# A change to a kernel

A Trainium2 kernel in raw Bass. Each change is traced through the code before it is run; then its result is given, and at the end why.

## The inputs

The reference program's inputs, by name, type and shape:

~~~text
r_dense_features: float32 [2048, 128]
ids: int32 [2048, 26]
tbl_0: float32 [1000, 128]
tbl_1: float32 [1000, 128]
tbl_2: float32 [1000, 128]
tbl_3: float32 [125000, 128]
tbl_4: float32 [1250, 128]
tbl_5: float32 [1000, 128]
tbl_6: float32 [1000, 128]
tbl_7: float32 [12500, 128]
tbl_8: float32 [1000, 128]
tbl_9: float32 [1250, 128]
tbl_10: float32 [12500, 128]
tbl_11: float32 [1000, 128]
tbl_12: float32 [1250, 128]
tbl_13: float32 [1250, 128]
tbl_14: float32 [12500, 128]
tbl_15: float32 [12500, 128]
tbl_16: float32 [1250, 128]
tbl_17: float32 [12500, 128]
tbl_18: float32 [1000, 128]
tbl_19: float32 [1000, 128]
tbl_20: float32 [1250, 128]
tbl_21: float32 [12500, 128]
tbl_22: float32 [12500, 128]
tbl_23: float32 [12500, 128]
tbl_24: float32 [1250, 128]
tbl_25: float32 [1250, 128]
W_top1: float32 [607, 512]
b_top1: float32 [512]
W_top2: float32 [512, 256]
b_top2: float32 [256]
W_top3: float32 [256, 1]
~~~

## The kernel

This version passes the check below. Parts that the changes do not touch are left out, as marked.

~~~python
import concourse.bass as bass
from concourse import mybir
from contextlib import ExitStack
BATCH = 2048
EMBED = 128
VOCAB = [1000, 1000, 1000, 125000, 1250, 1000, 1000, 12500, 1000, 1250, 12500, 1000, 1250,
         1250, 12500, 12500, 1250, 12500, 1000, 1000, 1250, 12500, 12500, 12500, 1250, 1250]
SPARSE = len(VOCAB)
FEATURES = SPARSE + 1
PAIRS = FEATURES * (FEATURES - 1) // 2
HIDDEN1, HIDDEN2 = 512, 256
ONE_HOT = 9
ROWS = 1000
ROW_PARTS = 125
ROW_CHUNKS = ROWS // ROW_PARTS
ONE_HOT_TABLES = [f for f, v in enumerate(VOCAB) if v == ROWS][:ONE_HOT]
GATHER_TABLES = [f for f in range(SPARSE) if f not in ONE_HOT_TABLES]
GATHERED = len(GATHER_TABLES)
SLOTS = 1 + GATHERED
FEATURE_ORDER = [0] + [1 + f for f in GATHER_TABLES] + [1 + f for f in ONE_HOT_TABLES]
TILE = 128
SLAB_TILES = 2
SLAB = TILE * SLAB_TILES
SLABS = BATCH // SLAB
GROUP = 4
RIGHT = FEATURES - 1
BLOCK = GROUP * FEATURES
BLOCK_COLS = GROUP * RIGHT
QUARTER = TILE // GROUP
GROUPS = SLAB_TILES * QUARTER
REACH = FEATURES // 2
PAIR_ROWS = [(RIGHT + 1) * f + k - 1 for f in range(FEATURES - 1) for k in range(1, REACH + 1)]
PAIR_ROWS += list(range(REACH, RIGHT))
PAIR_CHUNK = 9 * REACH
PAIR_CHUNKS = PAIRS // PAIR_CHUNK
def triu_index(a, b):
    return a * FEATURES - a * (a + 1) // 2 + b - a - 1
def pair_weights_order():
    order = []
    for row in PAIR_ROWS:
        a, b = FEATURE_ORDER[row // RIGHT], FEATURE_ORDER[row % RIGHT + 1]
        order.append(triu_index(min(a, b), max(a, b)))
    return order
LOOKUP_BANKS, GRAM_BANKS, MLP_BANKS = 3, 3, 2
PER_BANK = 4
HOT_FILLS = ONE_HOT
TILE_FILLS = -(-SLOTS // PER_BANK)
FIRST_GATHERS = (TILE_FILLS - 1) * PER_BANK - 1
REST_GATHERS = GATHERED - FIRST_GATHERS
LOOKUP_FILLS = HOT_FILLS + SLAB_TILES * TILE_FILLS
GRAM_TILE_FILLS = QUARTER // 4
GRAM_FILLS = SLAB_TILES * GRAM_TILE_FILLS
MLP_FILLS = HIDDEN1 // 128 + HIDDEN2 // 128 + 1
HOT_BUFFERS = 2
HALF = ROW_CHUNKS // 2
ID_PARTS = [(0, 5), (5, ONE_HOT)]
IDS_AT_A_TIME = max(b - a for a, b in ID_PARTS)
H1_BUFFERS = 2
RAW_BUFFERS = 4
FIRST, LAST = (0, 0), (0, SLABS - 1)
def is_first(slab):
    return isinstance(slab[0], int) and sum(slab) == 0
def is_last(slab):
    return isinstance(slab[0], int) and slab == LAST
def later(slab, n):
    return slab[0], slab[1] + n
def total(slab, per, n=0):
    base = slab[1] * per + n
    return base if isinstance(slab[0], int) else slab[0] * per + base
def tile_fill(h, b):
    return HOT_FILLS + h * TILE_FILLS + b
def by_vector(fill):
    return fill >= HOT_FILLS and (fill - HOT_FILLS) % TILE_FILLS % 2 == 0
def emptied(fill, vector):
    return sum(by_vector(i) == vector for i in range(fill + 1))
def previous_user(fill, fills, banks):
    if fill >= banks:
        return 0, fill - banks
    return 1, max(i for i in range(fills) if i % banks == fill % banks)
def build(nc, dense, ids, hot_ids, tables, w_inter, w_dense, w2, unit_columns, out):
    f32, f32r, i32 = mybir.dt.float32, mybir.dt.float32r, mybir.dt.int32
    f16 = mybir.dt.float16
    ALU, ACT = mybir.AluOpType, mybir.ActivationFunctionType
    H1C, H2C = HIDDEN1 // 128, HIDDEN2 // 128
    with ExitStack() as ctx:
        def sb(name, shape, dt):
            return ctx.enter_context(nc.sbuf_tensor(name, shape, dt))
        def sem(name):
            return ctx.enter_context(nc.semaphore(name))
# ... lines 90 to 92 left out
        emb = sb("emb", [EMBED, SLAB_TILES, TILE, FEATURES], f32)
# ... lines 94 to 96 left out
        hot = [sb(f"hot{t}", [128, ROW_CHUNKS, SLAB], f32r) for t in range(HOT_BUFFERS)]
        table_high = [sb(f"table_high{t}", [ROW_PARTS, ROW_CHUNKS * EMBED], f32r) for t in range(ONE_HOT)]
        table_low = [sb(f"table_low{t}", [ROW_PARTS, ROW_CHUNKS * EMBED], f32r) for t in range(ONE_HOT)]
        stage = sb("stage", [128, BLOCK_COLS * GROUPS], f32)
        stage_v = stage[:, :].rearrange("p (c h q) -> p c h q", c=BLOCK_COLS, h=SLAB_TILES)
        raw_cols = ROW_CHUNKS * EMBED
        raw = [stage[0:ROW_PARTS, (t % RAW_BUFFERS) * raw_cols:(t % RAW_BUFFERS + 1) * raw_cols]
               for t in range(ONE_HOT)]
        w1p_at, w2_at = RAW_BUFFERS * raw_cols, RAW_BUFFERS * raw_cols + PAIR_CHUNKS * HIDDEN1
        assert w2_at + H1C * HIDDEN2 <= BLOCK_COLS * GROUPS
        w1p = stage[0:PAIR_CHUNK, w1p_at:w2_at]
        w2r = stage[:, w2_at:w2_at + H1C * HIDDEN2]
        dense_high = sb("dense_high", [EMBED, GROUP, SLAB_TILES, QUARTER], f32r)
        dense_low = sb("dense_low", [EMBED, GROUP, SLAB_TILES, QUARTER], f32r)
# ... lines 111 to 129 left out
        scratch = nc.dram_tensor("pair_products", (FEATURES * RIGHT, SLAB), f32, kind="Internal").ap()
        lookup = [ctx.enter_context(nc.psum_tensor(f"lookup{i}", [128, 512], f32)) for i in range(LOOKUP_BANKS)]
        gram = [ctx.enter_context(nc.psum_tensor(f"gram{i}", [128, 512], f32)) for i in range(GRAM_BANKS)]
        mlp = [ctx.enter_context(nc.psum_tensor(f"mlp{i}", [128, 512], f32)) for i in range(MLP_BANKS)]
        idx_loaded = [sem(f"idx_loaded{h}") for h in range(SLAB_TILES)]
        dense_loaded = [sem(f"dense_loaded{h}") for h in range(SLAB_TILES)]
        first_gathered = [sem(f"first_gathered{h}") for h in range(SLAB_TILES)]
        rest_gathered = [sem(f"rest_gathered{h}") for h in range(SLAB_TILES)]
        raw_loaded = [sem(f"raw_loaded{t}") for t in range(ONE_HOT)]
        w1p_loaded = sem("w1p_loaded")
        w1p_high_split = sem("w1p_high_split")
# ... lines 141 to 145 left out
        w2_loaded = sem("w2_loaded")
# ... lines 147 to 155 left out
        low_split = sem("low_split")
        hot_made = sem("hot_made")
        first_half_used = sem("first_half_used")
        lookup_filled = sem("lookup_filled")
# ... lines 160 to 174 left out
        STORES = GROUP
        def mlp_bank(slab, fill):
            return (lookup + gram + mlp)[fill] if is_last(slab) else mlp[fill % MLP_BANKS]
        def copy_lookup(copy, fill):
            bank = lookup[fill % LOOKUP_BANKS]
            if fill < HOT_FILLS:
                return copy(emb[:, :, :, SLOTS + fill:SLOTS + fill + 1].rearrange("p h s f -> p (h s f)"),
                            bank[:, 0:SLAB])
            h, b = divmod(fill - HOT_FILLS, TILE_FILLS)
            n = min(PER_BANK, SLOTS - b * PER_BANK)
            return copy(emb[:, h, :, b * PER_BANK:b * PER_BANK + n].rearrange("p s f -> p f s"),
                        bank[:, 0:n * TILE].rearrange("p (f s) -> p f s", f=n))
        block = ctx.enter_context(nc.Block())
        @block.sync
        def _(sp):
            def load_ids(slab, h):
                sp.wait_ge(first_gathered[h], total(slab, 16 * FIRST_GATHERS))
                sp.wait_ge(rest_gathered[h], total(slab, 16 * REST_GATHERS))
                sp.dma_start(idx[h][:, :], ids[bass.ds(total(slab, SLAB, h * TILE), TILE), :]).then_inc(idx_loaded[h], 16)
            def load_dense(slab, h):
                if not is_first(slab):
                    sp.wait_ge(lookup_filled, total(later(slab, -1), LOOKUP_FILLS, tile_fill(h + 1, 0)))
                sp.dma_start(rows[h][:, 0:EMBED],
                             dense[bass.ds(total(slab, SLAB, h * TILE), TILE), :]).then_inc(dense_loaded[h], 16)
            def load_hot_ids(slab, part):
                if not (is_first(slab) and part == 0):
                    sp.wait_ge(hot_ids_converted, total(slab, 2, part))
                lo, hi = ID_PARTS[part]
                sp.dma_start(hot_ids_i[:, 0:hi - lo, :],
                             hot_ids[lo:hi, bass.ds(total(slab, SLAB), SLAB)].partition_broadcast(128)
                             ).then_inc(hot_ids_loaded, 16)
            def load_table(t):
                sp.dma_start(raw[t], tables[ONE_HOT_TABLES[t]].rearrange("(p k) d -> p (k d)", k=ROW_CHUNKS)
                             ).then_inc(raw_loaded[t], 16)
# ... lines 209 to 215 left out
            def bounce(slab):
                if is_last(slab):
                    sp.wait_ge(gram_emptied, total(slab, GRAM_FILLS, GRAM_TILE_FILLS))
                    store_products([0])
                    sp.wait_ge(gram_emptied, total(slab, GRAM_FILLS, GRAM_FILLS))
                    store_products([1])
                else:
                    sp.wait_ge(gram_emptied, total(slab, GRAM_FILLS, GRAM_FILLS))
                    store_products([0, 1])
                stored = 2 * STORES if is_last(slab) else STORES
                sp.wait_ge(products_stored, total(slab, 16 * STORES, 16 * stored))
                per = PAIR_CHUNK // REACH
                for c in range(PAIR_CHUNKS):
                    n = min(per, FEATURES - 1 - c * per)
                    src = bass.AP(scratch.tensor, (RIGHT + 1) * c * per * SLAB,
                                  [[(RIGHT + 1) * SLAB, n], [SLAB, REACH], [1, SLAB]])
                    sp.dma_start(inter[0:n * REACH, c, :], src).then_inc(inter_loaded[c], 16)
                sp.dma_start(inter[PAIR_CHUNK - REACH:PAIR_CHUNK, PAIR_CHUNKS - 1, :],
                             scratch[REACH:RIGHT, :]).then_inc(inter_loaded[PAIR_CHUNKS - 1], 16)
            def slab_steps(slab):
                if not is_last(slab):
                    load_hot_ids(later(slab, 1), 0)
                    for h in range(SLAB_TILES):
                        load_ids(later(slab, 1), h)
                        load_dense(later(slab, 1), h)
                    load_hot_ids(later(slab, 1), 1)
                bounce(slab)
            sp.dma_start(idx[0][:, :], ids[0:TILE, :]).then_inc(idx_loaded[0], 16)
            load_hot_ids(FIRST, 0)
            load_table(0)
            load_table(1)
            sp.dma_start(idx[1][:, :], ids[TILE:2 * TILE, :]).then_inc(idx_loaded[1], 16)
            load_dense(FIRST, 0)
            load_table(2)
            load_hot_ids(FIRST, 1)
            load_table(3)
            sp.dma_start(w1p.rearrange("p (c n) -> p c n", c=PAIR_CHUNKS),
                         w_inter.rearrange("(c p) n -> p c n", p=PAIR_CHUNK)).then_inc(w1p_loaded, 16)
            sp.dma_start(w2r.rearrange("p (c n) -> p c n", c=H1C),
                         w2.rearrange("(c p) n -> p c n", p=128)).then_inc(w2_loaded, 16)
            for t in range(RAW_BUFFERS, ONE_HOT):
                sp.wait_ge(low_split, t - RAW_BUFFERS + 1)
                load_table(t)
            load_dense(FIRST, 1)
            sp.dma_start(w1d.rearrange("p (c n) -> p c n", c=2),
                         w_dense.rearrange("(c p) n -> p c n", p=EMBED)).then_inc(w1d_loaded, 16)
            sp.dma_start(columns[:, :], unit_columns).then_inc(columns_loaded, 16)
            slab_steps(FIRST)
            with sp.Fori(0, SLABS - 2) as i:
                slab_steps((i, 1))
            slab_steps(LAST)
            sp.wait_ge(mlp_emptied, SLABS * MLP_FILLS)
            sp.dma_start(out, y[:, :]).then_inc(y_stored, 16)
            sp.wait_ge(y_stored, 16)
        @block.gpsimd
        def _(pool):
            def gather_tile(slab, h):
                pool.wait_ge(idx_loaded[h], total(slab, 16, 16))
                if not is_first(slab):
                    pool.wait_ge(lookup_filled, total(later(slab, -1), LOOKUP_FILLS, tile_fill(h + 1, 0)))
                pool.nop(nofuse=True)
                for n, f in enumerate(GATHER_TABLES):
                    nc.gpsimd.indirect_dma_start(
                        rows[h][:, (1 + n) * EMBED:(2 + n) * EMBED], None, tables[f],
                        bass.IndirectOffsetOnAxis(idx[h][:, f:f + 1], axis=0)).then_inc(
                        first_gathered[h] if n < FIRST_GATHERS else rest_gathered[h], 16)
            nc.gpsimd.iota(first_row[:, :], pattern=[[1, 1]], base=0, channel_multiplier=ROW_CHUNKS,
                           allow_small_or_imprecise_dtypes=True).then_inc(first_row_made, 1)
            nc.gpsimd.memset(ident[:, :], 0.0).then_inc(ident_zeroed, 1)
            pool.wait_ge(ident_zeroed, 1)
            nc.gpsimd.affine_select(out=ident[:, :], in_=ident[:, :], compare_op=ALU.not_equal, fill=1.0,
                                    base=0, pattern=[[-1, 128]], channel_multiplier=1).then_inc(ident_made, 1)
            for h in range(SLAB_TILES):
                gather_tile(FIRST, h)
            with pool.Fori(0, SLABS - 1) as i:
                for h in range(SLAB_TILES):
                    gather_tile((i, 1), h)
        @block.scalar
        def _(act):
            def mlp_evacuate(slab, fill):
                act.wait_ge(mlp_filled, total(slab, MLP_FILLS, fill + 1))
                bank = mlp_bank(slab, fill)
                if fill < H1C:
                    if fill >= H1_BUFFERS:
                        act.wait_ge(h1_split, total(slab, H1C, fill - H1_BUFFERS + 1))
                    ins = nc.scalar.activation(h1[:, fill % H1_BUFFERS, :], bank[:, 0:SLAB], ACT.Relu, bias=b1s[:, fill:fill + 1])
                elif fill < H1C + H2C:
                    m = fill - H1C
                    ins = nc.scalar.activation(h2[:, m, :], bank[:, 0:SLAB], ACT.Relu, bias=b2s[:, m:m + 1])
                else:
                    ins = nc.scalar.copy(y[:, bass.ds(total(slab, SLAB_TILES), SLAB_TILES)], bank[:, 0:SLAB_TILES])
                ins.then_inc(mlp_emptied, 1)
            def empty(slab, *fills):
                for fill in fills:
                    if not by_vector(fill):
                        act.wait_ge(lookup_filled, total(slab, LOOKUP_FILLS, fill + 1))
                        copy_lookup(nc.scalar.copy, fill).then_inc(scalar_emptied, 1)
            def empty_tile(slab, h, *banks):
                empty(slab, *(tile_fill(h, b) for b in banks))
            def gram_evacuate(slab, h):
                for b in range(GRAM_TILE_FILLS):
                    fill = h * GRAM_TILE_FILLS + b
                    act.wait_ge(gram_filled, total(slab, GRAM_FILLS, fill + 1))
                    src = gram[fill % GRAM_BANKS][0:BLOCK, 0:4 * BLOCK_COLS].rearrange("p (q c) -> p q c", q=4)
                    dst = stage_v[0:BLOCK, :, h, 4 * b:4 * b + 4].rearrange("p c q -> p q c")
                    nc.scalar.copy(dst, src).then_inc(gram_emptied, 1)
            def split_high(t):
                act.wait_ge(raw_loaded[t], 16)
                nc.scalar.copy(table_high[t][:, :], raw[t]).then_inc(high_split, 1)
            def slab_steps(slab):
                def mlp_of_previous(*fills):
                    if not is_first(slab):
                        for fill in fills:
                            mlp_evacuate(later(slab, -1), fill)
                for t in range(ONE_HOT):
                    empty(slab, t)
                    if is_first(slab) and t + LOOKUP_BANKS < ONE_HOT:
                        split_high(t + LOOKUP_BANKS)
                    elif is_first(slab) and t == ONE_HOT - LOOKUP_BANKS:
                        act.wait_ge(w1p_loaded, 16)
                        nc.scalar.copy(w1p_high[:, :], w1p).then_inc(w1p_high_split, 1)
                    elif is_first(slab) and t == ONE_HOT - LOOKUP_BANKS + 1:
                        act.wait_ge(w2_loaded, 16)
                        nc.scalar.copy(w2_high[:, :], w2r).then_inc(w2_high_split, 1)
                if is_first(slab):
                    act.wait_ge(columns_loaded, 16)
                if is_last(slab):
                    empty_tile(slab, 0, *range(TILE_FILLS))
                    mlp_of_previous(0)
                else:
                    empty_tile(slab, 0, 0, 1)
                    mlp_of_previous(0)
                    empty_tile(slab, 0, 2)
                    mlp_of_previous(1)
                    empty_tile(slab, 0, *range(3, TILE_FILLS))
                    mlp_of_previous(2)
                if is_first(slab):
                    act.wait_ge(low_split, ONE_HOT)
                    act.wait_ge(w1p_low_split, 1)
                    act.wait_ge(w2_low_split, 1)
                else:
                    act.wait_ge(products_stored, total(slab, 16 * STORES))
                gram_evacuate(slab, 0)
                if is_last(slab):
                    empty_tile(slab, 1, *range(TILE_FILLS))
                    gram_evacuate(slab, 1)
                    mlp_of_previous(*range(1, MLP_FILLS))
                else:
                    mlp_of_previous(3)
                    empty_tile(slab, 1, *range(3))
                    mlp_of_previous(4)
                    empty_tile(slab, 1, *range(3, TILE_FILLS))
                    mlp_of_previous(5)
                    gram_evacuate(slab, 1)
                    mlp_of_previous(6)
            for t in range(LOOKUP_BANKS):
# ... lines 372 to 379 left out
        def _(dve):
            def empty(slab, *fills):
                for fill in fills:
                    if by_vector(fill):
                        dve.wait_ge(lookup_filled, total(slab, LOOKUP_FILLS, fill + 1))
                        if fill in (tile_fill(0, 0), tile_fill(1, 0)) and not is_first(slab):
                            dve.wait_ge(dense_copied, total(slab, 1))
                        copy_lookup(nc.vector.tensor_copy, fill).then_inc(vector_emptied, 1)
            def empty_tile(slab, h, *banks):
                empty(slab, *(tile_fill(h, b) for b in banks))
            def convert_hot_ids(slab, part):
                dve.wait_ge(hot_ids_loaded, total(slab, 2 * 16, 16 * (part + 1)))
                if not is_first(slab):
                    dve.wait_ge(hot_made, total(slab, 2 * ONE_HOT))
                lo, hi = ID_PARTS[part]
                nc.vector.tensor_scalar(hot_ids_h[:, lo:hi, :], hot_ids_i[:, 0:hi - lo, :], first_row[:, 0:1], None,
                                        ALU.subtract).then_inc(hot_ids_converted, 1)
                dve.wait_ge(hot_ids_converted, total(slab, 2, part + 1))
            def make_hot(slab, t):
                for k in range(ROW_CHUNKS):
                    back, n = (0, t - HOT_BUFFERS + 1) if t >= HOT_BUFFERS else (1, ONE_HOT + t - HOT_BUFFERS + 1)
                    if not (back and is_first(slab)):
                        if k == 0:
                            dve.wait_ge(first_half_used, total(later(slab, -back), ONE_HOT, n))
                        if k == HALF:
                            dve.wait_ge(lookup_filled, total(later(slab, -back), LOOKUP_FILLS, n))
                    last = nc.vector.tensor_scalar(hot[t % HOT_BUFFERS][:, k, :], hot_ids_h[:, t, :],
                                                   float(k), None, ALU.is_equal)
                    if k % HALF == HALF - 1:
                        last.then_inc(hot_made, 1)
            def split_low(t):
                dve.wait_ge(high_split, t + 1)
                nc.vector.tensor_tensor(table_low[t][:, :], raw[t], table_high[t][:, :], ALU.subtract).then_inc(low_split, 1)
            def split_w1d():
                dve.wait_ge(w1d_loaded, 16)
                nc.vector.tensor_tensor(w1d[:, 0:HIDDEN1], w1d[:, 0:HIDDEN1], w1d[:, HIDDEN1:2 * HIDDEN1],
                                        ALU.add).then_inc(w1d_added, 1)
                dve.wait_ge(w1d_added, 1)
                nc.vector.tensor_copy(w1d_high[:, :], w1d[:, 0:HIDDEN1]).then_inc(w1d_high_split, 1)
                dve.wait_ge(w1d_high_split, 1)
                nc.vector.tensor_tensor(w1d_low[:, :], w1d[:, 0:HIDDEN1], w1d_high[:, :],
                                        ALU.subtract).then_inc(w1d_low_split, 1)
            def split_w1p_w2():
                dve.wait_ge(w1p_high_split, 1)
                nc.vector.tensor_tensor(w1p_low[:, :], w1p, w1p_high[:, :], ALU.subtract).then_inc(w1p_low_split, 1)
                dve.wait_ge(w2_high_split, 1)
                nc.vector.tensor_tensor(w2_low[:, :], w2r, w2_high[:, :], ALU.subtract).then_inc(w2_low_split, 1)
            def split_h1(slab, *chunks):
                for m in chunks:
                    dve.wait_ge(mlp_emptied, total(slab, MLP_FILLS, m + 1))
                    nc.vector.tensor_copy(h1_high[:, m, :], h1[:, m % H1_BUFFERS, :]).then_inc(h1_high_split, 1)
                    dve.wait_ge(h1_high_split, total(slab, H1C, m + 1))
                    nc.vector.tensor_tensor(h1_low[:, m, :], h1[:, m % H1_BUFFERS, :], h1_high[:, m, :],
                                            ALU.subtract).then_inc(h1_split, 1)
            def split_inter(slab):
                for c in range(PAIR_CHUNKS):
                    loads = 2 if c == PAIR_CHUNKS - 1 else 1
                    dve.wait_ge(inter_loaded[c], total(later(slab, 1), 16 * loads))
                    nc.vector.tensor_copy(inter_high[:, c, :], inter[:, c, :]).then_inc(inter_high_split, 1)
                    dve.wait_ge(inter_high_split, total(slab, PAIR_CHUNKS, c + 1))
                    nc.vector.tensor_tensor(inter_low[:, c, :], inter[:, c, :], inter_high[:, c, :],
                                            ALU.subtract).then_inc(inter_split, 1)
            def copy_dense(slab):
                dve.wait_ge(vector_emptied, total(slab, emptied(LOOKUP_FILLS - 1, True), emptied(tile_fill(1, 0), True)))
                if not is_first(slab):
                    dve.wait_ge(mlp_filled, total(later(slab, -1), MLP_FILLS, H1C))
                src = emb[:, :, :, 0:1].rearrange("p h (q j) o -> p j h (q o)", j=GROUP)
                nc.vector.tensor_copy(dense_high[:, :, :, :], src).then_inc(dense_high_copied, 1)
                dve.wait_ge(dense_high_copied, total(slab, 1, 1))
                for h in range(SLAB_TILES):
                    last = nc.vector.tensor_tensor(dense_low[:, :, h, :], src[:, :, h, :], dense_high[:, :, h, :],
                                                   ALU.subtract)
                last.then_inc(dense_copied, 1)
            def slab_steps(slab):
                def split_h1_of_previous(m):
                    if not is_first(slab):
                        split_h1(later(slab, -1), m)
                for t in range(HOT_BUFFERS, ONE_HOT):
                    if is_first(slab):
                        split_low(t)
                    make_hot(slab, t)
                if is_first(slab):
                    split_w1p_w2()
                else:
                    split_inter(later(slab, -1))
                if is_last(slab):
                    empty_tile(slab, 0, *range(TILE_FILLS))
                    split_h1_of_previous(0)
                    empty_tile(slab, 1, *range(TILE_FILLS))
                    for m in range(1, H1C):
                        split_h1_of_previous(m)
                else:
                    empty_tile(slab, 0, 0, 1, 2)
                    split_h1_of_previous(0)
                    empty_tile(slab, 0, *range(3, TILE_FILLS))
                    split_h1_of_previous(1)
                    convert_hot_ids(later(slab, 1), 0)
                    make_hot(later(slab, 1), 0)
                    split_h1_of_previous(2)
                    make_hot(later(slab, 1), 1)
                    empty_tile(slab, 1, 0)
                    split_h1_of_previous(3)
                    empty_tile(slab, 1, *range(1, TILE_FILLS))
                copy_dense(slab)
                if not is_last(slab):
                    convert_hot_ids(later(slab, 1), 1)
                if is_first(slab):
                    split_w1d()
            dve.wait_ge(first_row_made, 1)
            convert_hot_ids(FIRST, 0)
            for t in range(HOT_BUFFERS):
# ... lines 491 to 501 left out
        def _(pe):
            def bank_free(slab, fill):
                back, prev = previous_user(fill, LOOKUP_FILLS, LOOKUP_BANKS)
                if not (back and is_first(slab)):
                    vector = by_vector(prev)
                    pe.wait_ge(vector_emptied if vector else scalar_emptied,
                               total(later(slab, -back), emptied(LOOKUP_FILLS - 1, vector), emptied(prev, vector)))
            def hot_lookups(slab):
                for t in range(ONE_HOT):
                    bank_free(slab, t)
                    if is_first(slab):
                        pe.wait_ge(low_split, t + 1)
                    for k in range(ROW_CHUNKS):
                        if k % HALF == 0:
                            pe.wait_ge(hot_made, total(slab, 2 * ONE_HOT, 2 * t + k // HALF + 1))
                        for part in (table_high, table_low):
                            last = nc.tensor.matmul(lookup[t % LOOKUP_BANKS][:, 0:SLAB],
                                                    part[t][:, k * EMBED:(k + 1) * EMBED],
                                                    hot[t % HOT_BUFFERS][0:ROW_PARTS, k, :],
                                                    start=(k == 0 and part is table_high),
                                                    stop=(k == ROW_CHUNKS - 1 and part is table_low))
                        if k == HALF - 1:
                            last.then_inc(first_half_used, 1)
                    last.then_inc(lookup_filled, 1)
            def transposes(slab, h, *banks):
                for b in banks:
                    if b == 0:
                        pe.wait_ge(first_gathered[h], total(later(slab, 1), 16 * FIRST_GATHERS))
                        pe.wait_ge(dense_loaded[h], total(slab, 16, 16))
                    if b == TILE_FILLS - 1:
                        pe.wait_ge(rest_gathered[h], total(later(slab, 1), 16 * REST_GATHERS))
                    fill = tile_fill(h, b)
                    bank_free(slab, fill)
                    for i in range(min(PER_BANK, SLOTS - b * PER_BANK)):
                        f = b * PER_BANK + i
                        last = nc.tensor.transpose(lookup[fill % LOOKUP_BANKS][:, i * TILE:(i + 1) * TILE],
                                                   rows[h][:, f * EMBED:(f + 1) * EMBED], ident[:, :])
                    last.then_inc(lookup_filled, 1)
            def self_products(slab, h):
                for filled, vector in ((vector_emptied, True), (scalar_emptied, False)):
                    pe.wait_ge(filled, total(slab, emptied(LOOKUP_FILLS - 1, vector),
                                             emptied(tile_fill(h + 1, 0) - 1, vector)))
                for b in range(GRAM_TILE_FILLS):
                    fill = h * GRAM_TILE_FILLS + b
                    back, prev = previous_user(fill, GRAM_FILLS, GRAM_BANKS)
                    if not (back and is_first(slab)):
                        pe.wait_ge(gram_emptied, total(later(slab, -back), GRAM_FILLS, prev + 1))
                    for i in range(4):
                        q = 4 * b + i
                        four = emb[:, h, q * GROUP:(q + 1) * GROUP, :]
                        last = nc.tensor.matmul(gram[fill % GRAM_BANKS][0:BLOCK, i * BLOCK_COLS:(i + 1) * BLOCK_COLS],
                                                four.rearrange("p j f -> p (j f)"), four[:, :, 1:FEATURES],
                                                start=True, stop=True)
                    last.then_inc(gram_filled, 1)
            def mlp_bank_free(slab, fill):
                back, prev = previous_user(fill, MLP_FILLS, MLP_BANKS)
                if not (back or is_last(slab)):
                    pe.wait_ge(mlp_emptied, total(slab, MLP_FILLS, prev + 1))
# ... lines 560 to 567 left out
            def three_products(dst, w_high, w_low, x_high, x_low, start, stop):
                nc.tensor.matmul(dst, w_high, x_high, start=start, stop=False)
                nc.tensor.matmul(dst, w_high, x_low, start=False, stop=False)
                return nc.tensor.matmul(dst, w_low, x_high, start=False, stop=stop)
            def layer1_ready(slab):
                pe.wait_ge(w1p_low_split, 1)
                pe.wait_ge(w1d_low_split, 1)
                pe.wait_ge(dense_copied, total(slab, 1, 1))
# ... lines 576 to 585 left out
            def last_layer1_dense():
                layer1_ready(LAST)
                pe.wait_ge(gram_emptied, SLABS * GRAM_FILLS)
                for m in range(H1C):
                    three_products(mlp_bank(LAST, m)[:, 0:SLAB], *layer1_input(m, 0), start=True, stop=False)
# ... lines 591 to 616 left out
            def layer3(slab):
                pe.wait_ge(columns_loaded, 16)
                pe.wait_ge(mlp_emptied, total(slab, MLP_FILLS, H1C + H2C))
                bank = mlp_bank(slab, MLP_FILLS - 1)
                for h in range(SLAB_TILES):
                    for c in range(H2C):
                        last = nc.tensor.matmul(bank[:, h:h + 1], h2[:, c, h * TILE:(h + 1) * TILE],
                                                w3s[:, c:c + 1], start=(c == 0), stop=(c == H2C - 1))
                last.then_inc(mlp_filled, 1)
            def slab_steps(slab):
                def of_previous(layer, *chunks):
                    if not is_first(slab):
                        layer(later(slab, -1), *chunks)
                hot_lookups(slab)
                if is_last(slab):
                    transposes(slab, 0, *range(TILE_FILLS))
                    of_previous(layer1, 0)
                    self_products(slab, 0)
                    transposes(slab, 1, *range(TILE_FILLS))
                    self_products(slab, 1)
                    of_previous(layer1, 1, 2, 3)
                    of_previous(layer2, 0, 1)
                    last_layer1_dense()
                else:
                    transposes(slab, 0, 0, 1)
                    of_previous(layer1, 0)
                    transposes(slab, 0, 2)
                    of_previous(layer1, 1)
                    transposes(slab, 0, *range(3, TILE_FILLS))
                    of_previous(layer1, 2)
                    self_products(slab, 0)
                    of_previous(layer1, 3)
                    transposes(slab, 1, *range(3))
                    of_previous(layer2, 0)
                    transposes(slab, 1, *range(3, TILE_FILLS))
                    of_previous(layer2, 1)
                    self_products(slab, 1)
                of_previous(layer3)
            pe.wait_ge(ident_made, 1)
            slab_steps(FIRST)
            with pe.Fori(0, SLABS - 2) as i:
# ... lines 658 to 662 left out
def kernel(**inputs):
# ... lines 664 to 668 left out
    def given(name, a):
        a = np.ascontiguousarray(a)
        arrays[name] = a
        return nc.dram_tensor(name, a.shape, mybir.dt.from_np(a.dtype), kind="ExternalInput").ap()
# ... lines 673 to 678 left out
    w_inter = given("w_inter", w1[EMBED:EMBED + PAIRS][pair_weights_order()])
    w_dense = given("w_dense", np.concatenate([w1[:EMBED], w1[EMBED + PAIRS:]]))
    w2 = given("w2", inputs["W_top2"])
    unit_columns = given("unit_columns", np.concatenate(
        [np.asarray(inputs[name]).reshape(-1, 128).T for name in ("b_top1", "b_top2", "W_top3")], axis=1))
    out = nc.dram_tensor("out", (128, SLABS * SLAB_TILES), mybir.dt.float32, kind="ExternalOutput").ap()
# ... lines 685 to 690 left out
~~~

## The check

Each version is built for the chip and then run in the instruction-level simulator with its race detector on. The run must end, and the outputs must be finite and agree with the reference within bounds. A version can fail by a data race, a semaphore race, a deadlock, NaN or inf, wrong values, a read of memory that it has not written, or a refusal by the build. The simulator fills memory that was never written with NaN and refuses most reads of bytes that still belong to an earlier tile.

## Change 1, to the kernel above

~~~diff
--- before.py
+++ after.py
@@ -43,11 +43,11 @@
     return order
 LOOKUP_BANKS, GRAM_BANKS, MLP_BANKS = 3, 3, 2
 PER_BANK = 4
-HOT_FILLS = ONE_HOT
 TILE_FILLS = -(-SLOTS // PER_BANK)
-FIRST_GATHERS = (TILE_FILLS - 1) * PER_BANK - 1
-REST_GATHERS = GATHERED - FIRST_GATHERS
-LOOKUP_FILLS = HOT_FILLS + SLAB_TILES * TILE_FILLS
+FILLS = [("hot", 0), (0, 0), (0, 1), ("hot", 1), (0, 2), (0, 3), ("hot", 2), (0, 4)]
+FILLS += [("hot", t) for t in range(3, ONE_HOT)] + [(1, b) for b in range(TILE_FILLS)]
+LOOKUP_FILLS = len(FILLS)
+assert LOOKUP_FILLS == ONE_HOT + SLAB_TILES * TILE_FILLS
 GRAM_TILE_FILLS = QUARTER // 4
 GRAM_FILLS = SLAB_TILES * GRAM_TILE_FILLS
 MLP_FILLS = HIDDEN1 // 128 + HIDDEN2 // 128 + 1
@@ -56,7 +56,7 @@
 ID_PARTS = [(0, 5), (5, ONE_HOT)]
 IDS_AT_A_TIME = max(b - a for a, b in ID_PARTS)
 H1_BUFFERS = 2
-RAW_BUFFERS = 4
+RAW_BUFFERS = 6
 FIRST, LAST = (0, 0), (0, SLABS - 1)
 def is_first(slab):
     return isinstance(slab[0], int) and sum(slab) == 0
@@ -68,9 +68,14 @@
     base = slab[1] * per + n
     return base if isinstance(slab[0], int) else slab[0] * per + base
 def tile_fill(h, b):
-    return HOT_FILLS + h * TILE_FILLS + b
+    return FILLS.index((h, b))
+def hot_fill(t):
+    return FILLS.index(("hot", t))
+def bank_gathers(b):
+    return min(PER_BANK * (b + 1), SLOTS) - max(PER_BANK * b, 1)
 def by_vector(fill):
-    return fill >= HOT_FILLS and (fill - HOT_FILLS) % TILE_FILLS % 2 == 0
+    kind, b = FILLS[fill]
+    return kind != "hot" and b % 2 == 0
 def emptied(fill, vector):
     return sum(by_vector(i) == vector for i in range(fill + 1))
 def previous_user(fill, fills, banks):
@@ -102,9 +107,10 @@
         raw_cols = ROW_CHUNKS * EMBED
         raw = [stage[0:ROW_PARTS, (t % RAW_BUFFERS) * raw_cols:(t % RAW_BUFFERS + 1) * raw_cols]
                for t in range(ONE_HOT)]
-        w1p_at, w2_at = RAW_BUFFERS * raw_cols, RAW_BUFFERS * raw_cols + PAIR_CHUNKS * HIDDEN1
-        assert w2_at + H1C * HIDDEN2 <= BLOCK_COLS * GROUPS
-        w1p = stage[0:PAIR_CHUNK, w1p_at:w2_at]
+        w1p_at, w2_at = 3 * raw_cols, 5 * raw_cols
+        assert PAIR_CHUNKS * HIDDEN1 <= 2 * raw_cols and H1C * HIDDEN2 <= raw_cols
+        assert ONE_HOT - RAW_BUFFERS <= 3 and RAW_BUFFERS * raw_cols <= BLOCK_COLS * GROUPS
+        w1p = stage[0:PAIR_CHUNK, w1p_at:w1p_at + PAIR_CHUNKS * HIDDEN1]
         w2r = stage[:, w2_at:w2_at + H1C * HIDDEN2]
         dense_high = sb("dense_high", [EMBED, GROUP, SLAB_TILES, QUARTER], f32r)
         dense_low = sb("dense_low", [EMBED, GROUP, SLAB_TILES, QUARTER], f32r)
@@ -133,8 +139,7 @@
         mlp = [ctx.enter_context(nc.psum_tensor(f"mlp{i}", [128, 512], f32)) for i in range(MLP_BANKS)]
         idx_loaded = [sem(f"idx_loaded{h}") for h in range(SLAB_TILES)]
         dense_loaded = [sem(f"dense_loaded{h}") for h in range(SLAB_TILES)]
-        first_gathered = [sem(f"first_gathered{h}") for h in range(SLAB_TILES)]
-        rest_gathered = [sem(f"rest_gathered{h}") for h in range(SLAB_TILES)]
+        gathered = [[sem(f"gathered{h}_{b}") for b in range(TILE_FILLS)] for h in range(SLAB_TILES)]
         raw_loaded = [sem(f"raw_loaded{t}") for t in range(ONE_HOT)]
         w1p_loaded = sem("w1p_loaded")
         w1p_high_split = sem("w1p_high_split")
@@ -177,10 +182,10 @@
             return (lookup + gram + mlp)[fill] if is_last(slab) else mlp[fill % MLP_BANKS]
         def copy_lookup(copy, fill):
             bank = lookup[fill % LOOKUP_BANKS]
-            if fill < HOT_FILLS:
-                return copy(emb[:, :, :, SLOTS + fill:SLOTS + fill + 1].rearrange("p h s f -> p (h s f)"),
+            h, b = FILLS[fill]
+            if h == "hot":
+                return copy(emb[:, :, :, SLOTS + b:SLOTS + b + 1].rearrange("p h s f -> p (h s f)"),
                             bank[:, 0:SLAB])
-            h, b = divmod(fill - HOT_FILLS, TILE_FILLS)
             n = min(PER_BANK, SLOTS - b * PER_BANK)
             return copy(emb[:, h, :, b * PER_BANK:b * PER_BANK + n].rearrange("p s f -> p f s"),
                         bank[:, 0:n * TILE].rearrange("p (f s) -> p f s", f=n))
@@ -188,12 +193,12 @@
         @block.sync
         def _(sp):
             def load_ids(slab, h):
-                sp.wait_ge(first_gathered[h], total(slab, 16 * FIRST_GATHERS))
-                sp.wait_ge(rest_gathered[h], total(slab, 16 * REST_GATHERS))
+                for b in range(TILE_FILLS):
+                    sp.wait_ge(gathered[h][b], total(slab, 16 * bank_gathers(b)))
                 sp.dma_start(idx[h][:, :], ids[bass.ds(total(slab, SLAB, h * TILE), TILE), :]).then_inc(idx_loaded[h], 16)
             def load_dense(slab, h):
                 if not is_first(slab):
-                    sp.wait_ge(lookup_filled, total(later(slab, -1), LOOKUP_FILLS, tile_fill(h + 1, 0)))
+                    sp.wait_ge(lookup_filled, total(later(slab, -1), LOOKUP_FILLS, tile_fill(h, 0) + 1))
                 sp.dma_start(rows[h][:, 0:EMBED],
                              dense[bass.ds(total(slab, SLAB, h * TILE), TILE), :]).then_inc(dense_loaded[h], 16)
             def load_hot_ids(slab, part):
@@ -241,24 +246,25 @@
                     load_hot_ids(later(slab, 1), 1)
                 bounce(slab)
             sp.dma_start(idx[0][:, :], ids[0:TILE, :]).then_inc(idx_loaded[0], 16)
+            load_table(0)
             load_hot_ids(FIRST, 0)
-            load_table(0)
-            load_table(1)
+            load_dense(FIRST, 0)
             sp.dma_start(idx[1][:, :], ids[TILE:2 * TILE, :]).then_inc(idx_loaded[1], 16)
-            load_dense(FIRST, 0)
-            load_table(2)
+            for t in range(1, RAW_BUFFERS):
+                load_table(t)
             load_hot_ids(FIRST, 1)
-            load_table(3)
-            sp.dma_start(w1p.rearrange("p (c n) -> p c n", c=PAIR_CHUNKS),
-                         w_inter.rearrange("(c p) n -> p c n", p=PAIR_CHUNK)).then_inc(w1p_loaded, 16)
-            sp.dma_start(w2r.rearrange("p (c n) -> p c n", c=H1C),
-                         w2.rearrange("(c p) n -> p c n", p=128)).then_inc(w2_loaded, 16)
             for t in range(RAW_BUFFERS, ONE_HOT):
                 sp.wait_ge(low_split, t - RAW_BUFFERS + 1)
                 load_table(t)
             load_dense(FIRST, 1)
+            sp.wait_ge(low_split, 5)
+            sp.dma_start(w1p.rearrange("p (c n) -> p c n", c=PAIR_CHUNKS),
+                         w_inter.rearrange("(c p) n -> p c n", p=PAIR_CHUNK)).then_inc(w1p_loaded, 16)
             sp.dma_start(w1d.rearrange("p (c n) -> p c n", c=2),
                          w_dense.rearrange("(c p) n -> p c n", p=EMBED)).then_inc(w1d_loaded, 16)
+            sp.wait_ge(low_split, 6)
+            sp.dma_start(w2r.rearrange("p (c n) -> p c n", c=H1C),
+                         w2.rearrange("(c p) n -> p c n", p=128)).then_inc(w2_loaded, 16)
             sp.dma_start(columns[:, :], unit_columns).then_inc(columns_loaded, 16)
             slab_steps(FIRST)
             with sp.Fori(0, SLABS - 2) as i:
@@ -272,13 +278,13 @@
             def gather_tile(slab, h):
                 pool.wait_ge(idx_loaded[h], total(slab, 16, 16))
                 if not is_first(slab):
-                    pool.wait_ge(lookup_filled, total(later(slab, -1), LOOKUP_FILLS, tile_fill(h + 1, 0)))
+                    pool.wait_ge(lookup_filled, total(later(slab, -1), LOOKUP_FILLS, tile_fill(h, TILE_FILLS - 1) + 1))
                 pool.nop(nofuse=True)
                 for n, f in enumerate(GATHER_TABLES):
                     nc.gpsimd.indirect_dma_start(
                         rows[h][:, (1 + n) * EMBED:(2 + n) * EMBED], None, tables[f],
                         bass.IndirectOffsetOnAxis(idx[h][:, f:f + 1], axis=0)).then_inc(
-                        first_gathered[h] if n < FIRST_GATHERS else rest_gathered[h], 16)
+                        gathered[h][(1 + n) // PER_BANK], 16)
             nc.gpsimd.iota(first_row[:, :], pattern=[[1, 1]], base=0, channel_multiplier=ROW_CHUNKS,
                            allow_small_or_imprecise_dtypes=True).then_inc(first_row_made, 1)
             nc.gpsimd.memset(ident[:, :], 0.0).then_inc(ident_zeroed, 1)
@@ -327,28 +333,20 @@
                     if not is_first(slab):
                         for fill in fills:
                             mlp_evacuate(later(slab, -1), fill)
-                for t in range(ONE_HOT):
-                    empty(slab, t)
-                    if is_first(slab) and t + LOOKUP_BANKS < ONE_HOT:
+                for fill in range(tile_fill(1, 0)):
+                    empty(slab, fill)
+                    kind, t = FILLS[fill]
+                    if is_first(slab) and kind == "hot" and t + LOOKUP_BANKS < ONE_HOT:
                         split_high(t + LOOKUP_BANKS)
-                    elif is_first(slab) and t == ONE_HOT - LOOKUP_BANKS:
+                    elif is_first(slab) and kind == "hot" and t == ONE_HOT - LOOKUP_BANKS:
                         act.wait_ge(w1p_loaded, 16)
                         nc.scalar.copy(w1p_high[:, :], w1p).then_inc(w1p_high_split, 1)
-                    elif is_first(slab) and t == ONE_HOT - LOOKUP_BANKS + 1:
+                    elif is_first(slab) and kind == "hot" and t == ONE_HOT - LOOKUP_BANKS + 1:
                         act.wait_ge(w2_loaded, 16)
                         nc.scalar.copy(w2_high[:, :], w2r).then_inc(w2_high_split, 1)
                 if is_first(slab):
                     act.wait_ge(columns_loaded, 16)
-                if is_last(slab):
-                    empty_tile(slab, 0, *range(TILE_FILLS))
-                    mlp_of_previous(0)
-                else:
-                    empty_tile(slab, 0, 0, 1)
-                    mlp_of_previous(0)
-                    empty_tile(slab, 0, 2)
-                    mlp_of_previous(1)
-                    empty_tile(slab, 0, *range(3, TILE_FILLS))
-                    mlp_of_previous(2)
+                mlp_of_previous(0)
                 if is_first(slab):
                     act.wait_ge(low_split, ONE_HOT)
                     act.wait_ge(w1p_low_split, 1)
@@ -357,15 +355,15 @@
                     act.wait_ge(products_stored, total(slab, 16 * STORES))
                 gram_evacuate(slab, 0)
                 if is_last(slab):
+                    mlp_of_previous(*range(1, MLP_FILLS))
                     empty_tile(slab, 1, *range(TILE_FILLS))
                     gram_evacuate(slab, 1)
-                    mlp_of_previous(*range(1, MLP_FILLS))
                 else:
-                    mlp_of_previous(3)
-                    empty_tile(slab, 1, *range(3))
-                    mlp_of_previous(4)
-                    empty_tile(slab, 1, *range(3, TILE_FILLS))
-                    mlp_of_previous(5)
+                    mlp_of_previous(1)
+                    empty_tile(slab, 1, 0, 1)
+                    mlp_of_previous(2, 3)
+                    empty_tile(slab, 1, *range(2, TILE_FILLS))
+                    mlp_of_previous(4, 5)
                     gram_evacuate(slab, 1)
                     mlp_of_previous(6)
             for t in range(LOOKUP_BANKS):
@@ -402,7 +400,7 @@
                         if k == 0:
                             dve.wait_ge(first_half_used, total(later(slab, -back), ONE_HOT, n))
                         if k == HALF:
-                            dve.wait_ge(lookup_filled, total(later(slab, -back), LOOKUP_FILLS, n))
+                            dve.wait_ge(lookup_filled, total(later(slab, -back), LOOKUP_FILLS, hot_fill(n - 1) + 1))
                     last = nc.vector.tensor_scalar(hot[t % HOT_BUFFERS][:, k, :], hot_ids_h[:, t, :],
                                                    float(k), None, ALU.is_equal)
                     if k % HALF == HALF - 1:
@@ -454,31 +452,31 @@
                 def split_h1_of_previous(m):
                     if not is_first(slab):
                         split_h1(later(slab, -1), m)
+                empty_tile(slab, 0, 0)
                 for t in range(HOT_BUFFERS, ONE_HOT):
                     if is_first(slab):
                         split_low(t)
                     make_hot(slab, t)
+                    if t < HOT_BUFFERS + 2:
+                        empty_tile(slab, 0, 2 * (t - HOT_BUFFERS + 1))
                 if is_first(slab):
                     split_w1p_w2()
                 else:
                     split_inter(later(slab, -1))
+                split_h1_of_previous(0)
+                if not is_last(slab):
+                    convert_hot_ids(later(slab, 1), 0)
+                    for t in range(HOT_BUFFERS):
+                        make_hot(later(slab, 1), t)
+                split_h1_of_previous(1)
                 if is_last(slab):
-                    empty_tile(slab, 0, *range(TILE_FILLS))
-                    split_h1_of_previous(0)
+                    for m in range(2, H1C):
+                        split_h1_of_previous(m)
                     empty_tile(slab, 1, *range(TILE_FILLS))
-                    for m in range(1, H1C):
+                else:
+                    empty_tile(slab, 1, 0)
+                    for m in range(2, H1C):
                         split_h1_of_previous(m)
-                else:
-                    empty_tile(slab, 0, 0, 1, 2)
-                    split_h1_of_previous(0)
-                    empty_tile(slab, 0, *range(3, TILE_FILLS))
-                    split_h1_of_previous(1)
-                    convert_hot_ids(later(slab, 1), 0)
-                    make_hot(later(slab, 1), 0)
-                    split_h1_of_previous(2)
-                    make_hot(later(slab, 1), 1)
-                    empty_tile(slab, 1, 0)
-                    split_h1_of_previous(3)
                     empty_tile(slab, 1, *range(1, TILE_FILLS))
                 copy_dense(slab)
                 if not is_last(slab):
@@ -506,30 +504,28 @@
                     vector = by_vector(prev)
                     pe.wait_ge(vector_emptied if vector else scalar_emptied,
                                total(later(slab, -back), emptied(LOOKUP_FILLS - 1, vector), emptied(prev, vector)))
-            def hot_lookups(slab):
-                for t in range(ONE_HOT):
-                    bank_free(slab, t)
-                    if is_first(slab):
-                        pe.wait_ge(low_split, t + 1)
-                    for k in range(ROW_CHUNKS):
-                        if k % HALF == 0:
-                            pe.wait_ge(hot_made, total(slab, 2 * ONE_HOT, 2 * t + k // HALF + 1))
-                        for part in (table_high, table_low):
-                            last = nc.tensor.matmul(lookup[t % LOOKUP_BANKS][:, 0:SLAB],
-                                                    part[t][:, k * EMBED:(k + 1) * EMBED],
-                                                    hot[t % HOT_BUFFERS][0:ROW_PARTS, k, :],
-                                                    start=(k == 0 and part is table_high),
-                                                    stop=(k == ROW_CHUNKS - 1 and part is table_low))
-                        if k == HALF - 1:
-                            last.then_inc(first_half_used, 1)
-                    last.then_inc(lookup_filled, 1)
+            def hot_lookup(slab, t):
+                fill = hot_fill(t)
+                bank_free(slab, fill)
+                if is_first(slab):
+                    pe.wait_ge(low_split, t + 1)
+                for k in range(ROW_CHUNKS):
+                    if k % HALF == 0:
+                        pe.wait_ge(hot_made, total(slab, 2 * ONE_HOT, 2 * t + k // HALF + 1))
+                    for part in (table_high, table_low):
+                        last = nc.tensor.matmul(lookup[fill % LOOKUP_BANKS][:, 0:SLAB],
+                                                part[t][:, k * EMBED:(k + 1) * EMBED],
+                                                hot[t % HOT_BUFFERS][0:ROW_PARTS, k, :],
+                                                start=(k == 0 and part is table_high),
+                                                stop=(k == ROW_CHUNKS - 1 and part is table_low))
+                    if k == HALF - 1:
+                        last.then_inc(first_half_used, 1)
+                last.then_inc(lookup_filled, 1)
             def transposes(slab, h, *banks):
                 for b in banks:
                     if b == 0:
-                        pe.wait_ge(first_gathered[h], total(later(slab, 1), 16 * FIRST_GATHERS))
                         pe.wait_ge(dense_loaded[h], total(slab, 16, 16))
-                    if b == TILE_FILLS - 1:
-                        pe.wait_ge(rest_gathered[h], total(later(slab, 1), 16 * REST_GATHERS))
+                    pe.wait_ge(gathered[h][b], total(later(slab, 1), 16 * bank_gathers(b)))
                     fill = tile_fill(h, b)
                     bank_free(slab, fill)
                     for i in range(min(PER_BANK, SLOTS - b * PER_BANK)):
@@ -540,7 +536,7 @@
             def self_products(slab, h):
                 for filled, vector in ((vector_emptied, True), (scalar_emptied, False)):
                     pe.wait_ge(filled, total(slab, emptied(LOOKUP_FILLS - 1, vector),
-                                             emptied(tile_fill(h + 1, 0) - 1, vector)))
+                                             emptied(tile_fill(1, 0) - 1 if h == 0 else LOOKUP_FILLS - 1, vector)))
                 for b in range(GRAM_TILE_FILLS):
                     fill = h * GRAM_TILE_FILLS + b
                     back, prev = previous_user(fill, GRAM_FILLS, GRAM_BANKS)
@@ -627,31 +623,28 @@
                 def of_previous(layer, *chunks):
                     if not is_first(slab):
                         layer(later(slab, -1), *chunks)
-                hot_lookups(slab)
+                for kind, n in FILLS[:tile_fill(1, 0)]:
+                    if kind == "hot":
+                        hot_lookup(slab, n)
+                    else:
+                        transposes(slab, kind, n)
+                of_previous(layer1, 0)
+                self_products(slab, 0)
+                of_previous(layer1, 1)
                 if is_last(slab):
-                    transposes(slab, 0, *range(TILE_FILLS))
-                    of_previous(layer1, 0)
-                    self_products(slab, 0)
+                    of_previous(layer1, 2, 3)
+                    of_previous(layer2, 0, 1)
+                    of_previous(layer3)
                     transposes(slab, 1, *range(TILE_FILLS))
                     self_products(slab, 1)
-                    of_previous(layer1, 1, 2, 3)
-                    of_previous(layer2, 0, 1)
                     last_layer1_dense()
                 else:
-                    transposes(slab, 0, 0, 1)
-                    of_previous(layer1, 0)
-                    transposes(slab, 0, 2)
-                    of_previous(layer1, 1)
-                    transposes(slab, 0, *range(3, TILE_FILLS))
-                    of_previous(layer1, 2)
-                    self_products(slab, 0)
-                    of_previous(layer1, 3)
-                    transposes(slab, 1, *range(3))
-                    of_previous(layer2, 0)
-                    transposes(slab, 1, *range(3, TILE_FILLS))
-                    of_previous(layer2, 1)
+                    transposes(slab, 1, 0, 1)
+                    of_previous(layer1, 2, 3)
+                    transposes(slab, 1, *range(2, TILE_FILLS))
+                    of_previous(layer2, 0, 1)
                     self_products(slab, 1)
-                of_previous(layer3)
+                    of_previous(layer3)
             pe.wait_ge(ident_made, 1)
             slab_steps(FIRST)
             with pe.Fori(0, SLABS - 2) as i:
~~~

### Trace

1. The diff, hunk by hunk.
- Constants: `HOT_FILLS` and the two gather counts go. `FILLS` interleaves tile 0's transposes with the hot lookups; lookup banks follow its indices.
- `RAW_BUFFERS` 4 to 6; `w1p` and `w2r` now overlie raw buffers 3-4 and 5 of `stage`.
- `gathered[h][b]`, ten semaphores, replace four.
- `copy_lookup`, `load_ids`, `load_dense`, `gather_tile`: new counts.
- Sync prologue: tables reordered; `low_split` waits before the w1p and w2 loads.
- Scalar: empties fills 0..13 in order, then MLP evacuations regrouped.
- Vector: `make_hot` second-half wait through `hot_fill`; tile 0 emptied among the first hots; next slab's hots moved.
- Tensor: `hot_lookup` per table; layers regrouped.

2. Numbers. The 1000-row tables are 0,1,2,5,6,8,11,18,19, so GATHERED = 17, SLOTS = 18, TILE_FILLS = 5. FILLS: 0 hot0, 1 (0,0), 2 (0,1), 3 hot1, 4 (0,2), 5 (0,3), 6 hot2, 7 (0,4), 8..13 hot3..hot8, 14..18 tile 1. LOOKUP_FILLS = 19 and the assert holds. Vector empties 1,4,7,14,16,18; scalar empties the other 13. `bank_gathers` gives 3,4,4,4,2 = 17. No printed call remains with `tile_fill(2, 0)`.

3. Does each engine empty in fill order, as `emptied(prev, vector)` assumes? Vector: 1 at the start, 4 after `make_hot(2)`, 7 after `make_hot(3)`, then 14,16,18. Scalar: 0,2,3,5,6,8..13, then 15 and 17. Both ascend. Fills 0,1,2 of a later slab look back to 18,16,17 correctly. Bank reuse closes in `bank_free`.

4. Stage aliasing. Tables 6,7,8 take buffers 0,1,2 after `low_split` 1,2,3. w1p takes 3*1024 + 3*512 columns, ending within 5*1024, after `sp.wait_ge(low_split, 5)`. w2r takes 4*256 = 1024 columns of buffer 5 after `low_split` 6. Each low split follows its high split, so both raw readers are covered. 6*1024 = 6144 is at most 104*64 = 6656. `gram_evacuate` of the first slab waits for `low_split`, `w1p_low_split` and `w2_low_split`.

5. Could the first slab deadlock? Tensor fill 1 needs dense_loaded[0] and three gathers, neither dependent on vector. Vector empties 1, then splits and makes hot2; fill 4 needs only hot1, already made in the prologue (lines 491 to 501 are partly left out). `split_high(3)` follows fill 0, 4 follows fill 3, 5 follows fill 6, and 6,7,8 follow hot3,4,5. Vector's split_low(6) needs hot3 emptied, and hot3 needs only low_split 4. The scalar wait on w1p comes after hot6, when low_split 5 is already reachable. No cycle.

6. rows and idx. The dense load for the next slab waits for fill 2 or 15 (the count after slot 0 is read). Gathers wait for 8 or 19. The idx load waits for all five gather counts. Each gathered count waited on is the full sum of its slab, and later increments need the idx load or the tile's last fill first, so no other increments can meet it.

7. emb. Fill 1 of slab s+1 overwrites emb tile 0 early. Its tensor reader, `self_products(s, 1)` and before, is issued ahead of hot0 of s+1; the Trainium skill's tensor engine page says matmuls complete in program order, so `lookup_filled` covers it. `copy_dense` is covered by `dense_copied`.

8. Hot buffers. With `HOT_BUFFERS` = 2 and ONE_HOT = 9, hot8 is in hot[0] and hot7 in hot[1]. The next slab's hot0 goes to hot[0]. Which user does its wait name? `(1, ONE_HOT + t - HOT_BUFFERS + 1)` gives n = 8 for t = 0. At k = 0 it waits `first_half_used` >= 8, which is hot7's first half; at k = 4 it waits `lookup_filled` >= `hot_fill(7) + 1` = 13, which is hot7 done. hot8 is fill 13, so its completion is count 14. The wait names the wrong table for an odd ONE_HOT.

9. Did something else close that before? In the old vector order, `empty_tile(slab, 0, ...)` came before `make_hot(later(slab, 1), 0)` and waited for a fill after all nine hots (count 10 and up). The diff moves those empties in among hot2 and hot3, where the highest count waited is 8, for fill 7.

10. Does another wait now stand between? Middle slab: `split_h1_of_previous(0)` waits `mlp_emptied` for layer 1 chunk 0, which the tensor engine issues after fill 13. That orders hot8's reads before the new hot0. The last slab makes no next hots.

11. First slab: `split_h1_of_previous(0)` does nothing. Vector runs make_hot(8), then `split_w1p_w2`. Its latest wait, `w2_high_split`, comes from scalar after emptying hot7, fill 12, count 13. `convert_hot_ids((0,1), 0)` waits `hot_ids_loaded` >= 48; sync issues that load after `low_split` 6 and `hot_ids_converted` 2, neither involving hot8. Its `hot_made` >= 18 is vector's own production. Then `make_hot((0,1), 0)` runs with the two waits of step 8. Nothing waits for hot8's matmuls, which read `hot[0][0:ROW_PARTS, k, :]` for all k in fill 13. Vector's `tensor_scalar` into `hot[0][:, 0, :]` is unordered with them, and likewise k = 4..7 into the second half. This is a write after read on SBUF with no semaphore path.

12. Next, hot1 of slab 1: n = 9, waits for hot8, while hot[1] was last read by hot7; safe, but too late to protect hot[0].

13. Remaining MLP places. In slab s+1, layer 1 chunk 0 reuses mlp bank 0 after fill 6 of two slabs earlier; scalar copied that before emptying hot0, and fill 3's `bank_free` waits for that emptying. For the last slab, `self_products(slab, 1)` waits for all lookup empties and `last_layer1_dense` for the gram empties. Its moved `layer3` is evacuated by scalar before tile 1's empties. The rest of layer1, layer2 and last_layer1_products is left out and does not decide.

14. Forecast. The one fault found is the unordered overwrite of hot[0] by slab 1's first one-hot during or before slab 0's hot8 lookup. It is missing an ordering edge on every schedule, so a race detector should report it; wrong values would come only from an unlucky timing and later. No build refusal or hang precedes it.

Verdict before the run: it fails with a data race (chance of passing: 4 in 100).

### Result

The version failed with a data race.

~~~text
RaceCondition: Single-core race (core 0)
WRITE(hot0) without proper synchronization with prior op READ(hot0) which is PE instruction #148, but this WRITE is only synchronized with PE instructions through #146.
Prior Instruction I-1580 :  PE Matmult out=[dt.float32@lookup1_set:[[512, 128], [1, 256]]] in=[dt.float32r@hot0_set:[[2048, 125], [1, 256]], dt.float32r@table_low8_set:[[1024, 125], [1, 128]]] start_tensor_calc=False stop_tensor_calc=False tile_size=(128, 128) tile_position=(0, 0) 
Current Instruction I-938 : DVE TensorScalarPtr wait:S[first_half_used]>=8 out=[dt.float32r@hot0_set:[[2048, 128], [1, 256]]] in=[dt.float16@hot_ids_h_set:[[2304, 128], [1, 256]], 0] op0=AluOpType.is_equal reverse0=False op1=AluOpType.bypass reverse1=False apply_transpose=False is_tensor_scalar_addr=False is_scalar_tensor_tensor=False is_tensor_tensor_scan=False negate_second_output=False 
~~~

## Trying a fix

Steps 8 and 11 found this: DVE's write of `hot0` waits `first_half_used` >= 8, while PE #148 reads `hot0` with `table_low8`. #146 ends hot7: 8*16 matmuls plus 18 transposes. The wait must name hot8; the other printed bank reuses already go through `previous_user`.

~~~diff
--- before.py
+++ after.py
@@ -396,5 +396,6 @@
             def make_hot(slab, t):
                 for k in range(ROW_CHUNKS):
-                    back, n = (0, t - HOT_BUFFERS + 1) if t >= HOT_BUFFERS else (1, ONE_HOT + t - HOT_BUFFERS + 1)
+                    back, prev = previous_user(t, ONE_HOT, HOT_BUFFERS)
+                    n = prev + 1
                     if not (back and is_first(slab)):
                         if k == 0:
~~~

The next slab's hot0 now waits for `first_half_used` 9 and `lookup_filled` 14, and hot1 for 8 and 13; inside a slab the counts stay as they were. Hot8's lookup needs nothing that vector issues after these waits, so no cycle arises. The two halves of `hot[0]` are then both ordered. What remains is a fault in the regrouped layers that the race hid, or in lines left out; the printed waits show none. Chance of passing: 92 in 100.

The patched version passed the check.

The pass confirms that the reader named by `previous_user` closes the race. The patch cures the fault: each half of `hot[0]` waits for hot8's same half. Bank reuse does not all go through `previous_user`: `last_layer1_dense` relies on `pe.wait_ge(gram_emptied, SLABS * GRAM_FILLS)`. Not shown: the left-out lines, or a chip, where the patched version was not run.

## Why change 1 failed

The first write in a slab of each `hot[t % HOT_BUFFERS][:, k, :]` must be ordered, by its own wait or through other waits, after the matmuls that read that same `k` in the lookup of the last table of the previous slab with the same remainder by `HOT_BUFFERS`. The code's own indexing sets this rule. The miscount stood in the passing kernel, covered by vector's tile 0 empties. The Trainium skill's overview page calls unsynced concurrent access by independent engines a real hazard, so a chip is exposed too, though wrong values there are not shown.

The trace in hindsight. The forecast was right, by the real cause: steps 8, 9 and 11 decide and hold.

Step 5 is false in two phrases, though its conclusion holds. "fill 4 needs only hot1": `transposes` also waits for `gathered[0][2]` >= 64 and, for the bank, `vector_emptied` >= 1. "hot3 needs only low_split 4": it also waits for `hot_made` up to 8 and, for the bank, `scalar_emptied` >= 4. Vector makes hot3 before `split_low(6)`, so no cycle follows.

The patched version's pass settles the deadlock, aliasing, gather and bank doubts for the check. Steps 5, 10 and 13 rested partly on left-out lines.

To carry over. When a change moves work on an engine's queue, recompute which earlier user each buffer wait names, including the wrap to the next slab when the use count is not a multiple of the buffers, and check whether a moved wait had been covering a wrong count.
